# Four-layer stack of attention, latent attention, a state-space mixer and routed experts

A Trainium2 kernel in raw Bass, and a series of changes to it. Each change is traced through the code, then its result is given.

The kernel runs the layer string `AFSF` over 16 batches of 256 tokens kept in SBUF. Each attention layer is a software pipeline of slots with twelve steps: in slot c the prelude belongs to batch c, the score units to batches c - 1 and c - 2, the exponentials and value products to batches c - 2 and c - 3, and the projection to batch c - 3. Every engine walks the same step order, and `attention_slot` decides which batch and unit stands at each step. The eight PSUM banks are shared by hand: bank 6 carries transposes, projections and residual products, bank 7 projections, keys and the transposed maxima. Counting semaphores, most of them raised once or a fixed number of times per batch, order the engines.

## The inputs

The reference program's inputs, by name, type and shape:

~~~text
L0_attn_a_x: float32 [16, 256, 128]
L0_attn_a_Wqkv: float32 [128, 384]
L0_attn_a_bqkv: float32 [384]
L0_attn_a_Wproj: float32 [128, 128]
L0_attn_a_bproj: float32 [128]
L0_attn_b_ln_w: float32 [128]
L0_attn_b_ln_b: float32 [128]
L0_attn_b_W_in: float32 [128, 580]
L0_attn_b_dt_bias: float32 [4]
L0_attn_b_A_log: float32 [4]
L0_attn_b_D: float32 [4]
L0_attn_b_rms_w: float32 [256]
L0_attn_b_W_out: float32 [256, 128]
L0_ffn_norm1_w: float32 [128]
L0_ffn_norm2_w: float32 [128]
L0_ffn_Wq: float32 [128, 128]
L0_ffn_Wdkv: float32 [64, 128]
L0_ffn_Wuk: float32 [128, 64]
L0_ffn_Wuv: float32 [128, 64]
L0_ffn_Wo: float32 [128, 128]
L0_ffn_ln_g: float32 [64]
L0_ffn_ln_b: float32 [64]
L0_ffn_gate_w: float32 [4, 128]
L0_ffn_gate_b: float32 [4]
L0_ffn_W1: float32 [4, 512, 128]
L0_ffn_b1: float32 [4, 512]
L0_ffn_W2: float32 [4, 128, 512]
L0_ffn_b2: float32 [4, 128]
~~~

## The kernel

This version passes the check below. Parts that the changes do not touch are left out, as marked.

~~~python
from contextlib import ExitStack
import numpy as np
import concourse.bass as bass
from concourse import mybir
F32 = mybir.dt.float32
BF16 = mybir.dt.bfloat16
F16 = mybir.dt.float16
ALU = mybir.AluOpType
ACT = mybir.ActivationFunctionType
AX = mybir.AxisListType
P = 128
NB, T, C = 16, 256, 128
NT = T // P
H, HD = 16, 8
G, CL = 4, 4
LAT = 64
NE, DH = 4, 512
HC = DH // P
DI, DS, MH, MP = 256, 32, 4, 64
KQ = 6 * HD
KM = KQ + 3
UNITS = 12
VW, VPITCH = 3 * HD + 1, 3 * HD + 2
EXP_SHIFT = 8 * float(np.log(2.0))
SCALE = float(HD) ** -0.5
MASKED = -1e30
class Batch:
    def __init__(self, layer, x, residue, ring, count=NB):
        self.layer, self.x, self.ring, self.count = layer, x, ring, count
        self.m = residue % ring
        self.n = x + layer * count
        self.uses = len(range(self.m, count, ring))
        self.quot = None
    def first(self, d):
        return isinstance(self.x, int) and self.x < d
def batch(layer, it, c, ring, count=NB):
    b = Batch(layer, c if it is None else it * ring + c, c, ring, count)
    b.use = layer * b.uses + (c // ring if it is None else it + c // ring)
    b.it, b.c = it, c
    return b
def back(b, d):
    if b.first(d):
        return None
    return batch(b.layer, b.it, b.c - d, b.ring, b.count)
def done(b, d, per):
    if b.first(d):
        return b.layer * b.count * per or None
    return (b.n - d + 1) * per
def wait(eng, sem, value):
    if value is None or (isinstance(value, int) and value <= 0):
        return
    eng.wait_ge(sem, value)
def bf16_bits(v):
    return (np.ascontiguousarray(v, dtype=np.float32).view(np.uint32) >> 16).astype(np.uint16)
def constants():
# ... lines 56 to 61 left out
    for ok in (allowed_a, allowed_a.T, allowed_m, allowed_m.T):
        masks.append(np.tile(np.where(ok, 0.0, MASKED), (1, 4)))
# ... lines 64 to 83 left out
    return {
# ... lines 85 to 91 left out
        "c_rank": np.tile(np.arange(NE, 0, -1), (P, NE)).astype(f),
# ... lines 93 to 126 left out
def program(nc, x_in, w, out, layers="AFSF"):
    with ExitStack() as ctx:
        def sb(name, shape, dt=F32):
            return ctx.enter_context(nc.sbuf_tensor(name, shape, dt))
        def sem(name):
            return ctx.enter_context(nc.semaphore(name))
        bank = [ctx.enter_context(nc.psum_tensor(f"bank{i}", [P, 512], F32)) for i in range(8)]
        X = sb("X", [P, NB * T])
        X1 = sb("X1", [P, NB * T])
        W = {}
# ... lines 137 to 145 left out
        NBIAS = NE * C + C
# ... lines 147 to 155 left out
        XN = sb("XN", [P, 4 * P])
        HT = sb("HT", [P, 2, 512])
# ... lines 158 to 160 left out
        LN = sb("LN", [P, 2, LAT])
        LT = sb("LT", [LAT, T])
        roped = sb("roped", [P, 2, 512])
        RT = sb("RT", [P, 3, T])
        QKVG = sb("QKVG", [3 * HD * G, H * 64])
        VT = sb("VT", [P, T])
# ... lines 167 to 169 left out
        k_tiles = [sb(f"k_tile{i}", [P, H * T], BF16) for i in range(2)]
        def rows_of(tiles, m, lo, hi):
            base = 64 * (m % 2)
            return tiles[m // 2][base + lo:base + hi, :]
        VP = [sb(f"VP{i}", [P, NT * H * VPITCH], BF16) for i in range(3)]
        v_left = sb("v_left", [P, T])
        NM = sb("NM", [P, 3, H, 2])
        nm_rest = sb("nm_rest", [P, 2 * H])
        NMP = sb("NMP", [P, 3, 2 * H], BF16)
        NMT = sb("NMT", [6 * H, P], BF16)
        PR = sb("PR", [P, 4, 512])
        PH = sb("PH", [P, 4, 512], F16)
        PL = sb("PL", [P, 4, 512], F16)
        YS = sb("YS", [P, NT * H * HD])
        YO = sb("YO", [P, NT * H * HD])
        rec = sb("rec", [P, NT * H])
        exp_shift = sb("exp_shift", [P, 1])
        YT = sb("YT", [P, T])
# ... lines 188 to 190 left out
        LG = sb("LG", [P, 16])
        gmax = sb("gmax", [P, 2, 4])
        geq = sb("geq", [P, 2, 16])
        OH = sb("OH", [P, 2, 16])
        HID = [q[:, :].bitcast(F32).rearrange("p (c t) -> p c t", c=HC) for q in q_tiles]
        YE = sb("YE", [P, 2, 512])
        part_dram = nc.dram_tensor("part_dram", (3, 2, 3, HD, H, T), BF16).ap()
        a_dram = nc.dram_tensor("a_dram", (3, H, 3 * HD * G, 64), F32).ap()
# ... lines 199 to 207 left out
        S = {n: sem(n) for n in names}
# ... lines 209 to 213 left out
        N_LOADS = len(w)
        POOL_UNITS = (2, 5, 8, 11)
        Y_BANK = (5, 2)
        def xcols(b):
            return bass.ds(b.x * T, T)
        def xtile(b, t):
            return bass.ds(b.x * T + t * P, P)
        def tile_order(ap):
            return ap.rearrange("p (g x c) -> p x g c", g=G, x=NT)
        def settle(eng):
            eng.sem_inc(S["settled"], 1)
        def cnt(kind, b, a_per, m_per, k):
            if kind == "A":
                return b.x * a_per + k
            return NB * a_per + (b.n - NB) * m_per + k
        def dve_stats(dve, kind, b):
            wait(dve, S["rstd_steps"], cnt(kind, b, 2, 7, 0))
            wait(dve, S["x_normed"], cnt(kind, b, 2, 4, 0))
            for t in range(NT):
                dve.bn_stats(st[:, t, :], X[:, xtile(b, t)]).then_inc(S["x_bn"], 1)
            dve.wait_ge(S["x_bn"], b.n * 2 + 2)
            settle(dve)
            for t in range(NT):
                dve.bn_aggr(mv[:, t, :], st[:, t, :]).then_inc(S["x_moments"], 1)
        def dve_norm(dve, kind, b):
            dve.wait_ge(S["rstd_steps"], cnt(kind, b, 2, 7, 2 if kind == "A" else 7))
# ... lines 240 to 248 left out
        def dve_a_evac(dve, b):
            dve.wait_ge(S["a_proj"], b.x * 2 + 2)
            wait(dve, a_written[(b.m + 2) % 3], prev_use(b, 1, 16))
            for c in (2, 3):
                dve.tensor_scalar(QKVG[:, :].rearrange("p (t c) -> p c t", c=CL)[:, c, :],
                                  bank[6][0:96, (c - 2) * T:(c - 1) * T], W["a_b"][:, c:c + 1], None,
                                  ALU.add).then_inc(S["a_evac_dve"], 1)
        def dve_rope(dve, b, which):
            dve.wait_ge(S["q_ready" if which == 0 else "k_ready"], b.n - NB + 1)
            wait(dve, S["roped_sum"], (b.n - NB) * 2 + which)
            dve.tensor_tensor(roped[:, which, :], bank[7][:, :], W["c_rope"][:, :],
                              ALU.mult).then_inc(S["rope_product"], 1)
            dve.wait_ge(S["rope_product"], (b.n - NB) * 2 + which + 1)
            wait(dve, S["part_rest"], b.n * 2)
            wait(dve, S["part_hi"], b.n * 2)
# ... lines 264 to 283 left out
        def split_source(kind, op):
            return tile_order(RT[:, op, :]) if kind == "A" else RT[:, op, :]
        def as_source(kind, ap):
            return ap.rearrange("p (x g c) -> p x g c", g=G, x=NT) if kind == "A" else ap
# ... lines 288 to 294 left out
        def dve_max(dve, b, u):
            dve.wait_ge(S["scores_ready"], b.n * UNITS + u + 1)
            if u == 0:
                wait(dve, S["max_split"], done(b, 3, 4))
            q, j = u // 3, u % 3
            src = bank[3 + u % 2]
            if j < 2:
                h = 4 * q + 2 * j
                dve.tensor_reduce(NM[:, b.m, h:h + 2, 1], src[:, :].rearrange("p (h k) -> p h k", h=2),
                                  AX.X, ALU.max, negate=True).then_inc(S["score_maxed"], 1)
            else:
                dve.tensor_reduce(NM[:, b.m, 4 * q:4 * q + 4, 0], src[:, :].rearrange("p (h k) -> p h k", h=4),
                                  AX.X, ALU.max, negate=True).then_inc(S["score_maxed"], 1)
        def dve_v_rest(dve, kind, b):
            dve.wait_ge(S["v_hi"], b.n + 1)
            wait(dve, S["v_lo"], b.n)
            src = bank[6 if kind == "M" else 7][:, 0:T].rearrange("p (m d) -> p m d", d=HD)
            left = v_left[:, :].rearrange("p (m d) -> p m d", d=HD)
            dve.tensor_tensor(left, src, v_part(b, 0), ALU.subtract).then_inc(S["v_rest"], 1)
            dve.wait_ge(S["v_rest"], b.n + 1)
            dve.tensor_copy(v_part(b, 1), left).then_inc(S["v_mid"], 1)
        def exp_lo(eng, b, u):
            eng.wait_ge(S["exps_done"], b.n * UNITS + u + 1)
            pool = eng is nc.gpsimd
            if pool:
# ... lines 320 to 322 left out
        def wait_exp_lo(eng, b, u):
            mine = [v for v in range(UNITS) if (v in POOL_UNITS) == (u in POOL_UNITS)]
            eng.wait_ge(S["exp_lo_pool" if u in POOL_UNITS else "exp_lo_dve"], b.n * len(mine) + mine.index(u) + 1)
        def dve_y(dve, b):
            dve.wait_ge(S["pv_done"], (b.n + 1) * UNITS)
            wait(dve, S["y_normed"], b.n)
            for t in range(NT):
# ... lines 330 to 334 left out
            dve.wait_ge(S["y_summed"], b.n * 4 + 4)
            wait(dve, S["y_T"], b.n)
            dve.tensor_tensor(YO[:, :].rearrange("p (m d) -> p m d", d=HD),
                              YS[:, :].rearrange("p (m d) -> p m d", d=HD),
                              rec[:, :].unsqueeze(2).broadcast_to([P, NT * H, HD]),
                              ALU.mult).then_inc(S["y_normed"], 1)
        def dve_resid(dve, kind, b):
            dve.wait_ge(S["y_projected"], b.n + 1)
            dst = X if kind == "A" else X1
            dve.tensor_tensor(dst[:, xcols(b)], dst[:, xcols(b)], bank[6][:, T:2 * T],
                              ALU.add).then_inc(S["resid_added"], 1)
        def pool_rstd(pool, kind, b):
            pool.wait_ge(S["x_moments"], b.n * 2 + 2)
            s0 = cnt(kind, b, 2, 7, 0)
            wait(pool, S["x_normed"], cnt(kind, b, 2, 4, 0))
            rstd_chain(pool, S["rstd_steps"], s0, mv[:, 0:2, 1], rs, 2, kind != "A")
# ... lines 351 to 383 left out
        def pool_split(pool, b, op):
            pool.wait_ge(S["part_mid"], b.n * 2 + op + 1)
            wait(pool, parts_written[(b.m + 2) % 3], prev_use(b, 1, 96))
            settle(pool)
            pool.tensor_tensor(parts[:, op, 2, :], rest[:, op, :], parts[:, op, 1, :],
                               ALU.subtract).then_inc(S["part_lo"], 1)
        def pool_v_lo(pool, b):
            pool.wait_ge(S["v_mid"], b.n + 1)
            settle(pool)
            pool.tensor_tensor(v_part(b, 2), v_left[:, :].rearrange("p (m d) -> p m d", d=HD), v_part(b, 1),
                               ALU.subtract).then_inc(S["v_lo"], 1)
        def pool_a_v(pool, b):
            pool.wait_ge(a_loaded[b.m], b.use * 48 + 48)
            wait(pool, S["k_ready_a"], b.x)
            settle(pool)
            pool.tensor_copy(VT[:, :].rearrange("p (x g c) -> p x g c", g=G, x=NT),
                             tile_order(RT[:, 2, :])).then_inc(S["a_v_ordered"], 1)
        def pool_max_split(pool, b):
            nm = NM[:, b.m, :, :].rearrange("p h x -> p (h x)")
            pool.wait_ge(S["score_maxed"], (b.n + 1) * UNITS)
            wait(pool, S["max_T"], b.n)
            settle(pool)
            pool.tensor_copy(NMP[:, 0, :], nm).then_inc(S["max_split"], 1)
# ... lines 407 to 424 left out
        def act_a_evac(act, b):
            act.wait_ge(S["a_proj"], b.x * 2 + 1)
            wait(act, a_written[(b.m + 2) % 3], prev_use(b, 1, 16))
            for c in (0, 1):
                act.activation(QKVG[:, :].rearrange("p (t c) -> p c t", c=CL)[:, c, :],
                               bank[7][0:96, c * T:(c + 1) * T], ACT.Identity,
                               bias=W["a_b"][:, c:c + 1]).then_inc(S["a_evac_act"], 1)
        def act_latT(act, b):
            n = b.n - NB
            act.wait_ge(S["latT_psum"], n + 1)
            wait(act, S["v_ready"], n)
            act.activation(LT[:, :], bank[6][0:LAT, 0:T], ACT.Identity, scale=W["lat_cols"][:, 0:1],
                           bias=W["lat_cols"][:, 1:2]).then_inc(S["latT_ready"], 1)
        def act_v(act, kind, b):
            act.wait_ge(S["v_ready"] if kind == "M" else S["k_ready_a"], (b.n - NB if kind == "M" else b.x) + 1)
            wait(act, S["pv_done"], done(b, 3, UNITS))
            src = bank[6 if kind == "M" else 7][:, 0:T].rearrange("p (m d) -> p m d", d=HD)
            act.activation(v_part(b, 0), src, ACT.Copy).then_inc(S["v_hi"], 1)
        def act_split(act, kind, b, op):
            if kind == "A":
                act.wait_ge(a_loaded[b.m], b.use * 48 + 48)
            else:
                act.wait_ge(S["roped_sum"], (b.n - NB) * 2 + op + 1)
            wait(act, parts_written[(b.m + 2) % 3], prev_use(b, 1, 96))
            wait(act, S["part_rest"], b.n * 2)
            act.activation(as_source(kind, parts[:, op, 0, :]), split_source(kind, op),
                           ACT.Copy).then_inc(S["part_hi"], 1)
        def act_max_rows(act, b):
            act.wait_ge(S["max_T"], b.n + 1)
            wait(act, maxrow_landed[(b.m + 2) % 3], prev_use(b, 1, 16))
            act.activation(NMT[:, :], bank[7][0:6 * H, 0:P // 2].bitcast(BF16),
                           ACT.Copy).then_inc(S["max_rows"], 1)
            act.wait_ge(S["max_rows"], b.n + 1)
            act.dma_start(rows_of(q_tiles, b.m, KQ, KM).rearrange("p (n t) -> p n t", t=P),
                          NMT[:, :]).then_inc(maxrow_landed[b.m], 16)
        def act_exp(act, b, u):
            act.wait_ge(S["st_ready"], b.n * UNITS + u + 1)
            wait(act, S["pv_done"], b.n * UNITS + u - 3)
            act.activation(PH[:, u % 4, :], bank[u % 2][:, :], ACT.Exp, bias=exp_shift[:, :],
                           scale=SCALE).then_inc(S["exp_hi"], 1)
            act.activation(PR[:, u % 4, :], bank[u % 2][:, :], ACT.Exp, bias=exp_shift[:, :],
                           scale=SCALE).then_inc(S["exps_done"], 1)
        def act_y_T(act, kind, b):
            act.wait_ge(S["y_T"], b.n + 1)
            wait(act, S["y_projected"], b.n)
            for t in range(NT):
                src, dst = bank[6][:, T + t * P:T + (t + 1) * P], YT[:, t * P:(t + 1) * P]
                if kind == "A":
                    src = src.rearrange("p (g r c) -> p g r c", g=G, c=CL)
                    dst = dst.rearrange("p (r g c) -> p g r c", g=G, c=CL)
                act.activation(dst, src, ACT.Copy).then_inc(S["y_T_copied"], 1)
        def pe_T(pe, kind, b):
            pe.wait_ge(S["x_normed"], cnt(kind, b, 2, 4, 2))
            bank6_free(pe, kind, b)
            for t in range(NT):
                mm = pe.transpose(bank[6][:, t * P:(t + 1) * P], XN[:, t * P:(t + 1) * P], ident[:, :])
            mm.then_inc(S["xT_ready"], 1)
        def bank6_free(pe, kind, b):
            if kind == "A":
                wait(pe, S["a_evac_dve"], b.x * 2)
            else:
                wait(pe, S["v_rest"], b.n)
            wait(pe, S["resid_added"], done(b, 4, 1))
        def pe_a_proj(pe, b):
            pe.wait_ge(S["hT_ready"], b.n + 1)
            wait(pe, S["v_rest"], b.n)
            for c in range(CL):
                mm = pe.matmul(bank[7 if c < 2 else 6][0:96, (c % 2) * T:(c % 2 + 1) * T],
                               W["a_w"][:, c * 96:(c + 1) * 96], HT[:, 0, 0:T], start=True, stop=True)
                if c % 2:
                    mm.then_inc(S["a_proj"], 1)
        def pe_a_v(pe, b):
            pe.wait_ge(S["a_v_ordered"], b.x + 1)
            pe.wait_ge(S["a_evac_act"], b.x * 2 + 2)
            wait(pe, S["max_rows"], done(b, 2, 1))
            for t in range(NT):
                mm = pe.transpose(bank[7][:, t * P:(t + 1) * P], VT[:, t * P:(t + 1) * P], ident[:, :])
            mm.then_inc(S["k_ready_a"], 1)
        def pe_qlat(pe, b):
            n = b.n - NB
            pe.wait_ge(S["hT_ready"], b.n + 1)
            for t in range(NT):
                mm = pe.matmul(bank[6][:, t * LAT:(t + 1) * LAT], HT[:, 0, t * P:(t + 1) * P],
                               W["m_wdkv"][:, :], start=True, stop=True)
            mm.then_inc(S["lat_ready"], 1)
            wait(pe, S["rope_product"], n * 2)
            for r in range(2):
                mm = pe.matmul(bank[7][:, r * T:(r + 1) * T], W["m_wq"][:, r * P:(r + 1) * P], HT[:, 0, 0:T],
                               start=True, stop=True)
            mm.then_inc(S["q_ready"], 1)
        def pe_latT(pe, b):
            n = b.n - NB
            pe.wait_ge(S["lat_normed"], n * 2 + 2)
            settle(pe)
            for t in range(NT):
                mm = pe.transpose(bank[6][0:LAT, t * P:(t + 1) * P], LN[:, t, :], ident[:, :])
            mm.then_inc(S["latT_psum"], 1)
        def pe_kv(pe, b):
            n = b.n - NB
            pe.wait_ge(S["latT_ready"], n + 1)
            pe.wait_ge(S["rope_product"], n * 2 + 1)
            wait(pe, S["max_rows"], done(b, 2, 1))
            for r in range(2):
                mm = pe.matmul(bank[7][:, r * T:(r + 1) * T], W["m_wuk"][:, r * P:(r + 1) * P], LT[:, :],
                               start=True, stop=True)
            mm.then_inc(S["k_ready"], 1)
            for t in range(NT):
                mm = pe.matmul(bank[6][:, t * P:(t + 1) * P], LT[:, t * P:(t + 1) * P], W["m_wuv"][:, :],
                               start=True, stop=True)
            mm.then_inc(S["v_ready"], 1)
        def score_unit(pe, b, u, keys_out, mask, rows, dst, ready):
            q, j = u // 3, u % 3
            qp = rows_of(q_tiles, b.m, 0, rows).rearrange("p (h t) -> p h t", h=H)
            kp = rows_of(k_tiles, b.m, 0, rows).rearrange("p (h t) -> p h t", h=H)
            lhs, rhs = (kp, qp) if keys_out else (qp, kp)
            full, alone = (0, 1) if keys_out else (1, 0)
            if j < 2:
                for i in range(2):
                    h = 4 * q + 2 * j + i
                    pe.matmul(dst[:, i * T:(i + 1) * T], lhs[:, h, full * P:(full + 1) * P], rhs[:, h, :],
                              start=(i == 0), stop=False, skip_group_check=True)
                pe.matmul(dst[:, :].rearrange("p (i t) -> p i t", i=2)[:, :, full * P:(full + 1) * P],
                          identb[:, :], mask[:, 0:2 * P], start=False, stop=True,
                          skip_group_check=True).then_inc(ready, 1)
            else:
                for i in range(4):
                    h = 4 * q + i
                    pe.matmul(dst[:, i * P:(i + 1) * P], lhs[:, h, alone * P:(alone + 1) * P],
                              rhs[:, h, alone * P:(alone + 1) * P], start=(i == 0), stop=False,
                              skip_group_check=True)
                pe.matmul(dst[:, :], identb[:, :], mask, start=False, stop=True,
                          skip_group_check=True).then_inc(ready, 1)
        def masks(kind, keys_out):
            i = (0 if kind == "A" else 2) + keys_out
            return mask_tiles[:, i * 512:(i + 1) * 512]
        def pe_s(pe, kind, b, u):
            if u == 0:
                pe.wait_ge(qk_packed[b.m], b.use * 96 + 96)
            wait(pe, S["score_maxed"], b.n * UNITS + u - 1)
            score_unit(pe, b, u, 0, masks(kind, 0), KQ, bank[3 + u % 2], S["scores_ready"])
        def rope_count(b, ahead):
            n = (b.layer - 1) * NB
            if isinstance(b.x, int) and b.x + ahead >= NB:
                return (n + NB) * 2
            return (b.x + ahead + n) * 2 + 1
        def pe_max_T(pe, kind, b):
            pe.wait_ge(S["max_split"], b.n * 4 + 4)
            wait(pe, S["max_rows"], b.n)
            if kind == "A":
                pe.wait_ge(S["a_evac_act"], min2(b.x + 3, NB) * 2)
            else:
                pe.wait_ge(S["rope_product"], rope_count(b, 2))
            pe.transpose(bank[7][0:6 * H, 0:P // 2].bitcast(BF16),
                         NMP[:, :, :].rearrange("p a n -> p (a n)"), identb[:, :]).then_inc(S["max_T"], 1)
        def pe_st(pe, kind, b, u):
            if u == 0:
                pe.wait_ge(maxrow_landed[b.m], b.use * 16 + 16)
            wait(pe, S["exps_done"], b.n * UNITS + u - 1)
            score_unit(pe, b, u, 1, masks(kind, 1), KM, bank[u % 2], S["st_ready"])
        def v_part(b, i):
            return VP[b.m][:, :].rearrange("p (m c) -> p m c", c=VPITCH)[:, :, i * HD:(i + 1) * HD]
        def pe_pv(pe, b, u):
            if u == 0:
                pe.wait_ge(S["v_lo"], b.n + 1)
                wait(pe, S["y_summed"], b.n * 4)
            q, j = u // 3, u % 3
            def product(probs, cols, key_tile, h, query_tile, first=False):
                v = (key_tile * H + h) * VPITCH
                return pe.matmul(bank[Y_BANK[query_tile]][:, h * VPITCH:h * VPITCH + VW],
                                 probs[:, u % 4, cols * P:(cols + 1) * P], VP[b.m][:, v:v + VW],
                                 start=first, stop=False, skip_group_check=True)
            for probs in (PH, PL):
                if probs is PH:
                    pe.wait_ge(S["exp_hi"], b.n * UNITS + u + 1)
                else:
                    wait_exp_lo(pe, b, u)
                first = u == 0 and probs is PH
                if j < 2:
                    for i in range(2):
                        for t in range(NT):
                            mm = product(probs, 2 * i + t, 0, 4 * q + 2 * j + i, t, first and i == 0)
                else:
                    for i in range(4):
                        mm = product(probs, i, 1, 4 * q + i, 1)
            mm.then_inc(S["pv_done"], 1)
        def pe_y_T(pe, kind, b):
            pe.wait_ge(S["y_normed"], b.n + 1)
            if kind == "A":
                pe.wait_ge(S["a_evac_dve"], min2(b.x + 4, NB) * 2)
            else:
                pe.wait_ge(S["v_rest"], b.layer * NB + min2(b.x + 4, NB))
            wait(pe, S["resid_added"], b.n)
            for t in range(NT):
                mm = pe.transpose(bank[6][:, T + t * P:T + (t + 1) * P], YO[:, t * P:(t + 1) * P], ident[:, :])
            mm.then_inc(S["y_T"], 1)
        def pe_project(pe, kind, b):
            pe.wait_ge(S["y_T_copied"], b.n * 2 + 2)
            for t in range(NT):
                dst = bank[6][:, T + t * P:T + (t + 1) * P]
                if kind == "A":
                    pe.matmul(dst, ones3[:, :], bias_parts[:, NE * C:], start=(t == 0),
                              stop=False, skip_group_check=True)
                mm = pe.matmul(dst, YT[:, t * P:(t + 1) * P],
                               W["a_wo" if kind == "A" else "m_wo"][:, :], start=(kind != "A" and t == 0),
                               stop=True, skip_group_check=True)
            mm.then_inc(S["y_projected"], 1)
        def min2(a, b):
            return min(a, b) if isinstance(a, int) else a
        def prev_use(b, d, per):
            p = back(b, d)
            if p is None:
                return None
            return p.use * per + per
        def sp_a(sp, b):
            sp.wait_ge(S["a_evac_act"], b.x * 2 + 2)
            sp.wait_ge(S["a_evac_dve"], b.x * 2 + 2)
            sp.dma_start(a_dram[b.m].rearrange("h r t -> r h t"),
                         QKVG[:, :].rearrange("r (h t) -> r h t", h=H)).then_inc(a_written[b.m], 16)
# ... lines 643 to 648 left out
        def sp_parts(sp, b, op):
            sp.wait_ge(S["part_lo"], b.n * 2 + op + 1)
            for i in range(3):
                sp.dma_start(part_dram[b.m, op, i].rearrange("d h t -> h d t"),
                             parts[:, op, i, :]).then_inc(parts_written[b.m], 16)
        def sp_pack(sp, b):
            sp.wait_ge(parts_written[b.m], b.use * 96 + 96)
            settle(sp)
            wait(sp, S["st_ready"], done(b, 3, UNITS))
            settle(sp)
            flat = part_dram[b.m].rearrange("o i d h t -> o i d (h t)")
            row = 0
            for i in range(3):
                n = 3 - i
                sp.dma_start(rows_of(q_tiles, b.m, row, row + n * HD),
                             flat[0, i:i + 1].broadcast_to([n, HD, H * T])).then_inc(qk_packed[b.m], 16)
                sp.dma_start(rows_of(k_tiles, b.m, row, row + n * HD), flat[1, 0:n]).then_inc(qk_packed[b.m], 16)
                row += n * HD
        def attention_slot(kind, at):
            prelude = PRELUDE[kind]
            order = []
            def add(step, d, u=0):
                if at(d) is not None:
                    order.append((step, at(d), u))
            def unit(step, g, d):
                add(step, d if g >= 0 else d + 1, g % UNITS)
            for u in range(UNITS):
                unit("st", u - EX, 2)
                unit("lo", u - EX - 1, 2)
                for step, d in OTHERS.get(u, ()):
                    add(step, d)
                for step in prelude.get(u, ()):
                    add(step, 0)
                unit("s", u - S_AT, 1)
                if u == S_AT - 1:
                    add("max", 2)
                unit("pv", u - EX - 2, 2)
                if u == EX + 1:
                    add("y", 3)
            return order
        EX, S_AT = 7, 3
        OTHERS = {4: [("max_T", 2)], 10: [("y_T", 3)], 11: [("project", 3)]}
        PRELUDE = {"M": {0: ["stats"], 1: ["norm"], 2: ["T"], 3: ["proj"], 5: ["latnorm", "latT"], 6: ["split0"],
                         7: ["kv"], 9: ["split1", "pack"]},
                   "A": {0: ["stats"], 1: ["norm"], 2: ["T"], 3: ["proj"],
                         9: ["kv", "split0"], 10: ["split1", "pack"]}}
        def attention(eng, part, kind, layer):
            def slot(it, c):
                at = lambda d: None if it is None and not 0 <= c - d < NB else batch(layer, it, c - d, 3)
                for step, b, u in attention_slot(kind, at):
                    part(eng, kind, step, b, u)
            for c in range(3):
                slot(None, c)
            with eng.Fori(0, (NB - 4) // 3) as it:
                for c in range(3, 6):
                    slot(it, c)
            for c in range(NB - 1, NB + 3):
                slot(None, c)
        def dve_part(dve, kind, step, b, u):
            if step == "stats":
                dve_stats(dve, kind, b)
            elif step == "norm":
                dve_norm(dve, kind, b)
            elif step == "proj" and kind == "A":
                dve_a_evac(dve, b)
            elif step == "proj":
                dve_lat_stats(dve, b)
                dve_rope(dve, b, 0)
            elif step == "latnorm" and kind == "M":
                dve_lat_norm(dve, b)
            elif step == "kv":
                if kind == "M":
                    dve_rope(dve, b, 1)
                dve_v_rest(dve, kind, b)
            elif step == "lo" and u not in POOL_UNITS:
                exp_lo(dve, b, u)
            elif step in ("split0", "split1"):
                dve_split(dve, kind, b, int(step[-1]))
            elif step == "s":
                dve_max(dve, b, u)
            elif step == "y":
                dve_y(dve, b)
            elif step == "project":
                dve_resid(dve, kind, b)
        def pool_part(pool, kind, step, b, u):
            if step == "stats":
                pool_rstd(pool, kind, b)
            elif step == "proj" and kind == "M":
                pool_lat_rstd(pool, b)
            elif step == "kv":
# ... lines 739 to 741 left out
            elif step in ("split0", "split1"):
                pool_split(pool, b, int(step[-1]))
            elif step == "max":
                pool_max_split(pool, b)
            elif step == "lo" and u in POOL_UNITS:
                exp_lo(pool, b, u)
        def act_part(act, kind, step, b, u):
            if step == "T":
                act_hT(act, kind, b)
            elif step == "proj" and kind == "A":
                act_a_evac(act, b)
            elif step == "latT" and kind == "M":
                act_latT(act, b)
            elif step == "kv":
                act_v(act, kind, b)
            elif step in ("split0", "split1"):
                act_split(act, kind, b, int(step[-1]))
            elif step == "max_T":
                act_max_rows(act, b)
            elif step == "st":
                act_exp(act, b, u)
            elif step == "y_T":
                act_y_T(act, kind, b)
        def pe_part(pe, kind, step, b, u):
            if step == "T":
                pe_T(pe, kind, b)
            elif step == "proj":
                pe_a_proj(pe, b) if kind == "A" else pe_qlat(pe, b)
            elif step == "latT" and kind == "M":
                pe_latT(pe, b)
            elif step == "kv":
# ... lines 773 to 793 left out
        NU = NB // 2
        HID_BANK = (0, 1, 2, 5)
        def e_cols(b, t=None):
            return bass.ds(b.x * 2 * T, 2 * T) if t is None else bass.ds(b.x * 2 * T + t * P, P)
        def dve_e_stats(dve, b):
            wait(dve, S["e_rstd"], b.n * 4)
            for t in range(4):
                dve.bn_stats(st[:, t, :], X1[:, e_cols(b, t)]).then_inc(S["e_bn"], 1)
            dve.wait_ge(S["e_bn"], b.n * 4 + 4)
            settle(dve)
            for t in range(4):
                dve.bn_aggr(mv[:, t, :], st[:, t, :]).then_inc(S["e_moments"], 1)
        def pool_e_rstd(pool, b):
            s, v = S["e_rstd"], b.n * 4
# ... lines 808 to 821 left out
        def dve_e_norm(dve, b):
            dve.wait_ge(S["e_rstd"], b.n * 4 + 4)
            wait(dve, S["e_xT"], b.n)
            for t in range(4):
                dve.tensor_scalar(XN[:, t * P:(t + 1) * P], X1[:, e_cols(b, t)], rs[:, 3, t:t + 1], None,
                                  ALU.mult).then_inc(S["e_normed"], 1)
        def pe_e_T(pe, b):
            pe.wait_ge(S["e_normed"], b.n * 4 + 4)
            wait(pe, S["e_hT"], b.n)
            for t in range(4):
                mm = pe.transpose(bank[6][:, t * P:(t + 1) * P], XN[:, t * P:(t + 1) * P], ident[:, :])
            mm.then_inc(S["e_xT"], 1)
        def act_e_hT(act, b):
            act.wait_ge(S["e_xT"], b.n + 1)
            wait(act, S["hid_ready"], done(b, 2, NE * HC))
            act.activation(HT[:, b.m, :], bank[6][:, :], ACT.Identity,
                           scale=W["cols"][:, 1:2]).then_inc(S["e_hT"], 1)
# ... lines 839 to 845 left out
        def dve_e_route(dve, b):
# ... lines 847 to 849 left out
            dve.wait_ge(S["e_logits"], b.n + 1)
            wait(dve, S["ye_masked"], done(b, 2, NE))
            dve.tensor_tensor(LG[:, :], bank[7][:, 0:16], W["rows"][:, 0:16], ALU.add).then_inc(s, 1)
            dve.wait_ge(s, v + 1)
            dve.tensor_reduce(gmax[:, 0, :], grp(LG[:, :]), AX.X, ALU.max).then_inc(s, 1)
            dve.wait_ge(s, v + 2)
            dve.tensor_tensor(grp(geq[:, 0, :]), grp(LG[:, :]), wide(gmax[:, 0, :]), ALU.is_equal).then_inc(s, 1)
            dve.wait_ge(s, v + 3)
            dve.tensor_tensor(geq[:, 1, :], geq[:, 0, :], W["c_rank"][:, :], ALU.mult).then_inc(s, 1)
            dve.wait_ge(s, v + 4)
            dve.tensor_reduce(gmax[:, 1, :], grp(geq[:, 1, :]), AX.X, ALU.max).then_inc(s, 1)
            dve.wait_ge(s, v + 5)
            dve.tensor_tensor(grp(OH[:, b.m, :]), grp(geq[:, 1, :]), wide(gmax[:, 1, :]), ALU.is_equal).then_inc(s, 1)
# ... lines 863 to 870 left out
        def e_evac(eng, b, e, odd):
            for i in range(odd, HC, 2):
# ... lines 873 to 876 left out
                if odd:
                    eng.tensor_scalar(dst, src, bias, 0.0, ALU.add, ALU.max).then_inc(S["hid_dve"], 1)
                else:
                    eng.activation(dst, src, ACT.Relu, bias=bias).then_inc(S["hid_act"], 1)
# ... lines 881 to 912 left out
        def sp_out(sp, b):
            sp.wait_ge(S["ye_added"], (b.n + 1) * NE)
            sp.dma_start(out[bass.ds(b.x * 2 * T, 2 * T), :].rearrange("(t p) c -> p t c", p=P),
                         X[:, e_cols(b)].rearrange("p (t c) -> p t c", c=C)).then_inc(S["out_done"], 16)
        def expert_slot(part, eng, pre, b):
            def do(step, x, e=0):
                if x is not None:
                    part(eng, step, x, e)
# ... lines 921 to 932 left out
            do("out", b)
        def experts(eng, part, layer):
            def slot(it, c):
                at = lambda d: None if it is None and not 0 <= c - d < NU else batch(layer, it, c - d, 2, NU)
                expert_slot(part, eng, at(0), at(1))
# ... lines 938 to 955 left out
        def act_e_part(act, step, b, e):
            if step == "T":
                act_e_hT(act, b)
            elif step == "hid":
                e_evac(act, b, e, 0)
        def pool_e_part(pool, step, b, e):
            if step == "stats":
                pool_e_rstd(pool, b)
            elif step == "y":
                pool_e_add(pool, b, e)
# ... lines 966 to 974 left out
        def sp_e_part(sp, step, b, e):
            if step == "out" and b.layer == last_e and layers[-1] == "F":
                sp_out(sp, b)
        AD = sb("AD", [P, 2, NT * MH])
        dts = sb("dts", [P, 10, NT * MH])
        YN = sb("YN", [P, NT, DI])
        f32 = lambda t: t[:, :].bitcast(F32)
        SZ = f32(k_tiles[0]).rearrange("p (m t c) -> p m t c", m=2, t=NT)
        XD = f32(k_tiles[1])[:, 0:2 * NT * DI].rearrange("p (m t c) -> p m t c", m=2, t=NT)
        GM = f32(k_tiles[1])[:, 2 * NT * DI:2 * NT * DI + 6 * P].rearrange("p (m c) -> p m c", m=2)
        R0, R1 = f32(q_tiles[0])[:, 0:MH * T], f32(q_tiles[0])[:, MH * T:MH * (T + P)]
        L0, L1 = f32(q_tiles[1])[:, 0:MH * T], f32(q_tiles[1])[:, MH * T:MH * (T + P)]
        PRF = PR[:, :, :].rearrange("p a t -> p (a t)")
        M0, M1 = PRF[:, 0:MH * T], PRF[:, MH * T:MH * (T + P)]
        EZ = roped
        EB = rest[0:DS, :, :].rearrange("p a t -> p (a t)")
        BCS, BSIN = YE[0:DS, 0, :], YE[0:DS, 1, :]
        BCR, BCOS = QKVG[0:DS, 0:2 * T], QKVG[0:DS, 2 * T:4 * T]
        Y3 = RT[:, 0:2, :]
        YNT = parts[:, :, :, :].rearrange("p a b t -> p (a b t)").bitcast(F32)[:, 0:2 * T]
        DT, DT_STEPS = 9, 18
# ... lines 996 to 999 left out
        def dve_s_stats(dve, b):
            wait(dve, S["s_normed"], b.n * 5)
            for t in range(NT):
                dve.bn_stats(st[:, t, :], X[:, xtile(b, t)]).then_inc(S["s_bn"], 1)
            dve.wait_ge(S["s_bn"], b.n * 2 + 2)
            settle(dve)
            for t in range(NT):
                dve.bn_aggr(mv[:, t, :], st[:, t, :]).then_inc(S["s_moments"], 1)
        def pool_s_rstd(pool, b):
            pool.wait_ge(S["s_moments"], b.n * 2 + 2)
            rstd_chain(pool, S["s_rstd"], b.n * 7, mv[:, 0:2, 1], rs, 2, True)
# ... lines 1011 to 1027 left out
        def act_s_hT(act, b):
            act.wait_ge(S["s_xT"], b.n + 1)
            wait(act, S["s_dt_ready"], b.n)
            act.activation(HT[:, 0, 0:T], bank[6][:, 0:T], ACT.Identity, scale=W["cols"][:, 2:3],
                           bias=W["cols"][:, 3:4]).then_inc(S["s_hT"], 1)
# ... lines 1033 to 1065 left out
        def pe_s_rot(pe, b):
            pe.wait_ge(S["s_bcs"], b.n * 3 + 3)
            wait(pe, S["s_gm"], b.n)
            settle(pe)
            pe.matmul(bank[7][0:DS, :], W["c_turn"][:, :], BCS, start=True, stop=True).then_inc(S["s_rot"], 1)
        def pool_s_cos(pool, b):
            pool.wait_ge(S["s_bcs"], b.n * 3 + 3)
            wait(pool, S["s_bcr"], b.n * 2)
            settle(pool)
            pool.tensor_tensor(BCOS, BCS, W["c_rope_s"][:, 0:2 * T], ALU.mult).then_inc(S["s_bcos"], 1)
# ... lines 1076 to 1082 left out
        def pe_s_g(pe, b):
            pe.wait_ge(S["s_bcr"], b.n * 2 + 2)
            pe.matmul(bank[7][:, 0:T], BCR[:, 0:P], BCR[:, T:2 * T], start=True, stop=True)
            pe.matmul(bank[7][:, T:T + P], BCR[:, P:T], BCR[:, T + P:2 * T], start=True,
                      stop=True).then_inc(S["s_g"], 1)
        def dve_s_gm(dve, b):
            dve.wait_ge(S["s_g"], b.n + 1)
            wait(dve, S["s_m"], done(b, 2, 2))
            dve.tensor_tensor(GM[:, b.m, :], bank[7][:, 0:3 * P], W["c_upto"][:, :], ALU.mult).then_inc(S["s_gm"], 1)
        def dve_s_dt(dve, b, second):
            s, v = S["s_dt"], b.n * DT_STEPS
            x, neg, mag, u, den, ratio, sq, poly, pos, dt = (dts[:, k, :] for k in range(10))
            def step(k, ins):
                ins.then_inc(s, 1)
                dve.wait_ge(s, v + k)
# ... lines 1098 to 1114 left out
            step(17, dve.scalar_tensor_tensor(dt, poly, 2.0, pos, ALU.mult, ALU.add))
            wait(dve, S["s_r"], done(b, 2, 2))
            step(18, dve.tensor_tensor(AD[:, b.m, :].rearrange("p (t h) -> p t h", t=NT),
                                       dt.rearrange("p (t h) -> p t h", t=NT),
                                       a_neg[:, :].unsqueeze(1).broadcast_to([P, NT, MH]), ALU.mult))
        def act_s_dt(act, b):
            act.wait_ge(S["s_dt"], b.n * DT_STEPS + 3)
            act.activation(dts[:, 3, :], dts[:, 2, :], ACT.Exp, scale=-1.0).then_inc(S["s_u"], 1)
        def dve_s_silu(dve, b, t):
            s, v = S["s_silu"], b.n * 6 + 3 * t
            dve.wait_ge(S["s_ez"], b.n * 2 + t + 1)
            if t == 0:
                wait(dve, S["s_ysum"], done(b, 2, 4))
            dve.tensor_scalar(EZ[:, t, :], EZ[:, t, :], 1.0, None, ALU.add).then_inc(s, 1)
            dve.wait_ge(s, v + 1)
# ... lines 1130 to 1132 left out
        def pool_s_xd(pool, b):
            pool.wait_ge(S["s_silu"], b.n * 6 + 6)
            pool.wait_ge(S["s_dt"], b.n * DT_STEPS + 17)
            wait(pool, S["s_y"], done(b, 2, 1))
            heads = lambda ap: ap.rearrange("p (h c) -> p h c", h=MH)
            for t in range(NT):
# ... lines 1139 to 1169 left out
        def act_s_l(act, b):
            wait(act, S["s_m"], b.n * 2)
            for i, dst in enumerate((L0[:, 0:2 * T], L0[:, 2 * T:4 * T], L1)):
                act.wait_ge(S["s_seg"], b.n * 3 + i + 1)
                act.activation(dst, bank[3 + i][:, :], ACT.Exp).then_inc(S["s_l"], 1)
# ... lines 1175 to 1227 left out
        def dve_s_yn(dve, b):
            dve.wait_ge(S["s_yr"], b.n * 4 + 4)
            wait(dve, S["s_yT"], b.n)
            for t in range(NT):
                dve.tensor_scalar(YN[:, t, :], Y3[:, t, :], yrs[:, 3, t:t + 1], None, ALU.mult).then_inc(S["s_yn"], 1)
# ... lines 1233 to 1239 left out
        def act_s_yT(act, b):
            act.wait_ge(S["s_yT"], b.n + 1)
            wait(act, S["s_out"], b.n)
            for half in range(2):
                act.activation(YNT[:, half * T:(half + 1) * T], bank[5][:, half * T:(half + 1) * T], ACT.Identity,
                               scale=W["cols"][:, 4 + half:5 + half]).then_inc(S["s_yTe"], 1)
# ... lines 1246 to 1253 left out
        def dve_s_resid(dve, b):
            dve.wait_ge(S["s_out"], b.n + 1)
            dve.tensor_tensor(X[:, xcols(b)], X[:, xcols(b)], bank[5][:, 0:T], ALU.add).then_inc(S["s_resid_added"], 1)
        yrs = sb("yrs", [P, 4, 2])
        MIXER_ORDER = (("pre", "stats"), ("main", "seg"), ("pre", "norm"), ("pre", "proj"), ("pre", "exps"),
# ... lines 1259 to 1338 left out
        def sp_s_part(sp, step, b):
            pass
        def before(eng, i):
# ... lines 1342 to 1358 left out
            else:
                eng.wait_ge(S["resid_added"], NB)
        def ones_rows(eng, n):
            for i in range(3):
                eng.memset(rows_of(k_tiles, i, 32, 64), 1.0).then_inc(S["ones_rows"], 1)
                eng.wait_ge(S["ones_rows"], n + i + 1)
        def run(eng, att, exp, mix):
            f = 0
            for i, kind in enumerate(layers):
# ... lines 1368 to 1370 left out
                elif kind == "F":
                    attention(eng, att, "M", f + 1)
                    eng.wait_ge(S["resid_added"], (f + 2) * NB)
                    experts(eng, exp, f)
                    f += 1
# ... lines 1376 to 1433 left out
        def _(act):
            act.wait_ge(S["loaded"], 16 * N_LOADS)
            act.wait_ge(S["bias_split"], 7)
            act.activation(a_neg[:, :], W["rows"][:, 24:28], ACT.Exp).then_inc(S["bias_split"], 1)
            run(act, act_part, act_e_part, act_s_part)
        @block.tensor
        def _(pe):
            run(pe, pe_part, pe_e_part, pe_s_part)
LAYERS = "AFSF"
INPUTS = ["L0_attn_a_x"]
def kernel(**inputs):
# ... lines 1445 to 1451 left out
    aps = {k: nc.dram_tensor(k, v.shape, mybir.dt.from_np(v.dtype), kind="ExternalInput").ap()
           for k, v in arrays.items()}
    out = nc.dram_tensor("out", (NB * T, C), F32, kind="ExternalOutput").ap()
# ... lines 1455 to 1459 left out
~~~

## The check

Each version is built for the chip and then run in the instruction-level simulator with its race detector on. The run must end, and the outputs must be finite and agree with the reference within bounds. A version can fail by a data race (a PSUM bank conflict among them), a semaphore race, a deadlock, NaN or inf, wrong values, a read of memory that it has not written, or a refusal by the build. The simulator fills memory that was never written with NaN and refuses most reads of bytes that still belong to an earlier tile.

## Change 1, to the kernel above

~~~diff
--- before.py
+++ after.py
@@ -609,11 +609,7 @@
             mm.then_inc(S["pv_done"], 1)
         def pe_y_T(pe, kind, b):
             pe.wait_ge(S["y_normed"], b.n + 1)
-            if kind == "A":
-                pe.wait_ge(S["a_evac_dve"], min2(b.x + 4, NB) * 2)
-            else:
-                pe.wait_ge(S["v_rest"], b.layer * NB + min2(b.x + 4, NB))
-            wait(pe, S["resid_added"], b.n)
+            pe.wait_ge(S["max_rows"], b.layer * NB + min2(b.x + 2, NB))
             for t in range(NT):
                 mm = pe.transpose(bank[6][:, T + t * P:T + (t + 1) * P], YO[:, t * P:(t + 1) * P], ident[:, :])
             mm.then_inc(S["y_T"], 1)
~~~

The change replaces the waits of `pe_y_T` on `a_evac_dve`, `v_rest` and `resid_added` with one wait on `max_rows`. Two things are to be checked: whether the reads of `bank[6]` by `dve_a_evac`, `dve_v_rest` and `dve_resid` have finished before `pe_y_T` writes there, and whether `max_rows` can reach the awaited count in every slot without first needing that `pe_y_T`.

`pe_y_T` of batch x stands at step 10 of slot x + 3. It keeps `pe.wait_ge(S["y_normed"], b.n + 1)`, answered by the last multiply of `dve_y` at step 8. On VectorE `dve_a_evac` of batch x + 3 stands at step 3, `dve_v_rest` of an M layer at step 7, and `dve_resid` of batch x - 1 at step 11 of slot x + 2. All precede that multiply, and the Trainium skill's page "PSUM — Partial Sum Buffer" gives VectorE a strict FIFO queue. The `y_normed` increment therefore covers all three reads. In an A layer `dve_v_rest` reads bank 7.

The new count covers batches 0 to x + 1 of the layer. `act_max_rows` of batch x + 1 runs at step 4 of slot x + 3. At step 7 `pe_st` unit 0 of that batch already waits for `maxrow_landed`, whose DMA ScalarE issues behind its own wait on `max_rows`. For x = 15 the count is clamped to 16, reached in slot 17. Inside the loop x ends at 11, so the unclamped count ends at 13. No wait needs its own `pe_y_T`.

Verdict: it passes the check.

Result: the version passed the check.

## Change 2, to the kernel above

~~~diff
--- before.py
+++ after.py
@@ -484,7 +484,6 @@
                 wait(pe, S["a_evac_dve"], b.x * 2)
             else:
                 wait(pe, S["v_rest"], b.n)
-            wait(pe, S["resid_added"], done(b, 4, 1))
         def pe_a_proj(pe, b):
             pe.wait_ge(S["hT_ready"], b.n + 1)
             wait(pe, S["v_rest"], b.n)
~~~

The change removes the wait on `resid_added` from `bank6_free`, which `pe_T` calls before its transposes. Two things are to be checked: whether `dve_resid` of four batches earlier has read `bank[6]` columns `T` to `2 * T` before `pe_a_proj` overwrites them, and whether `pe_T` in both layer kinds writes `bank[6]` only when no `dve_resid` is still reading that bank.

For `c = 3` `pe_a_proj` of batch x writes columns 256 to 511 of `bank[6]` at step 3 of slot x. `dve_resid` of batch x - 4 reads them at step 11 of slot x - 1, where `project` precedes the `s` step, so VectorE's next work is `dve_max` unit 8 of batch x - 2. Take x = 4: at step 1 of slot 4 `pe_s` issues unit 10 of batch 2 and waits for `score_maxed` at 2 * 12 + 10 - 1 = 33, which is units 0 to 8 of batch 2. VectorE is strict FIFO, so the add of batch 0 ended before count 33, two steps ahead of the projection.

Both entries of `PRELUDE` hold `2: ["T"]`, so `pe_T` comes one step after that `pe_s` in either kind and inherits its wait. The following add, of batch x - 3, waits for `y_projected`, which TensorE raises at step 11 of slot x, behind `pe_T`. Layer 0 has no add before slot 3. At later layers the printed waits `eng.wait_ge(S["resid_added"], NB)` in `before` and `(f + 2) * NB` in `run` stand between layers.

Verdict: it passes the check.

Result: the version passed the check.

## Change 3, to the kernel above

~~~diff
--- before.py
+++ after.py
@@ -452,7 +452,7 @@
         def act_max_rows(act, b):
             act.wait_ge(S["max_T"], b.n + 1)
             wait(act, maxrow_landed[(b.m + 2) % 3], prev_use(b, 1, 16))
-            act.activation(NMT[:, :], bank[7][0:6 * H, 0:P // 2].bitcast(BF16),
+            act.activation(NMT[:, :], bank[6][0:6 * H, T:T + P // 2].bitcast(BF16),
                            ACT.Copy).then_inc(S["max_rows"], 1)
             act.wait_ge(S["max_rows"], b.n + 1)
             act.dma_start(rows_of(q_tiles, b.m, KQ, KM).rearrange("p (n t) -> p n t", t=P),
@@ -686,8 +686,8 @@
                 if u == EX + 1:
                     add("y", 3)
             return order
-        EX, S_AT = 7, 3
-        OTHERS = {4: [("max_T", 2)], 10: [("y_T", 3)], 11: [("project", 3)]}
+        EX, S_AT = 7, 4
+        OTHERS = {6: [("max_T", 2)], 10: [("y_T", 3)], 11: [("project", 3)]}
         PRELUDE = {"M": {0: ["stats"], 1: ["norm"], 2: ["T"], 3: ["proj"], 5: ["latnorm", "latT"], 6: ["split0"],
                          7: ["kv"], 9: ["split1", "pack"]},
                    "A": {0: ["stats"], 1: ["norm"], 2: ["T"], 3: ["proj"],
~~~

The change makes `act_max_rows` read `bank[6]` from column `T`, and moves the `s` and `max` steps one unit later and `max_T` two. Two things are to be checked: whether the waits of `pe_max_T` and `pe_kv` can all be met in the new step order, and whether the columns `act_max_rows` reads hold what `pe_max_T` transposed for that batch.

`pe_max_T` of batch x now stands at step 6 of slot x + 2. The twelfth maximum and `max` fall at step 3. In an A layer the last awaited `a_evac_act` comes from step 3; in an M layer `rope_count(b, 2)` is reached by the query product of `dve_rope` at step 3. `pe_kv` of batch x + 2, at step 7, needs `max_rows` through batch x, raised at step 6. Every awaited count lies ahead of its wait.

The transpose writes `bank[7][0:6 * H, 0:P // 2]`, while ScalarE reads columns 256 to 319 of `bank[6]`. In slot 2 these hold fp32 sums of batch 2, written by the `c = 3` matmul of `pe_a_proj` at step 3. The read is ordered: `dve_a_evac` precedes the twelfth maximum in VectorE's FIFO, and `max_T` follows that maximum.

`bitcast(BF16)` cuts 96 * 64 = 6144 words into 12288 halves. The lower half of an fp32 word is sixteen mantissa bits, and read as bf16 it is NaN or infinite when eight given bits are all one. For arbitrary mantissas that is about 6144 / 256 = 24 elements, so `act_max_rows` takes non-finite input.

Verdict: it produces NaN or inf.

Result: the version produced NaN or inf.

~~~text
NonfiniteError: bank6 has 22 nan elements, 0.17903645833333331%
~~~

## Change 4, to the kernel above

~~~diff
--- before.py
+++ after.py
@@ -670,24 +670,29 @@
             def add(step, d, u=0):
                 if at(d) is not None:
                     order.append((step, at(d), u))
-            def unit(step, g, d):
-                add(step, d if g >= 0 else d + 1, g % UNITS)
+            def unit(step, g):
+                add(step, 2 if g >= 0 else 3, g % UNITS)
             for u in range(UNITS):
-                unit("st", u - EX, 2)
-                unit("lo", u - EX - 1, 2)
-                for step, d in OTHERS.get(u, ()):
-                    add(step, d)
+                unit("st", u - EX)
+                unit("lo", u - EX - 1)
+                if u == 0:
+                    add("max_T", 2)
+                if u == EX + 2:
+                    add("y_T", 3)
+                if u == EX + 3:
+                    add("project", 3)
                 for step in prelude.get(u, ()):
                     add(step, 0)
-                unit("s", u - S_AT, 1)
-                if u == S_AT - 1:
-                    add("max", 2)
-                unit("pv", u - EX - 2, 2)
+                if S_AT <= u < S_AT + UNITS // 2:
+                    add("s", 1, 2 * (u - S_AT))
+                    add("s", 1, 2 * (u - S_AT) + 1)
+                if u == S_AT + UNITS // 2 - 1:
+                    add("max", 1)
+                unit("pv", u - EX - 2)
                 if u == EX + 1:
                     add("y", 3)
             return order
-        EX, S_AT = 7, 3
-        OTHERS = {4: [("max_T", 2)], 10: [("y_T", 3)], 11: [("project", 3)]}
+        EX, S_AT = 2, 5
         PRELUDE = {"M": {0: ["stats"], 1: ["norm"], 2: ["T"], 3: ["proj"], 5: ["latnorm", "latT"], 6: ["split0"],
                          7: ["kv"], 9: ["split1", "pack"]},
                    "A": {0: ["stats"], 1: ["norm"], 2: ["T"], 3: ["proj"],
~~~

The change reschedules the attention slot: score units run two per step, `max` follows in the same slot, and `max_T`, `st`, `pv`, `y_T` and `project` move earlier. Two things are to be checked: whether the `a_evac_act` and `rope_product` counts awaited by `pe_max_T` come from steps ahead of it, and whether the `v_rest` count awaited by `pe_y_T` does too.

`max_T` of batch x stands at step 0 of slot x + 2, while `proj` stays at step 3. In slot 2 `pe_max_T` of batch 0 waits for `min2(b.x + 3, NB) * 2` = 6 of `a_evac_act`. `act_a_evac` adds two per batch, so batches 0 and 1 have given 4; the rest belongs to batch 2 at step 3. At step 0 ScalarE meets `act_max_rows` of batch 0 first, whose `act.wait_ge(S["max_T"], b.n + 1)` needs 1 while the count is 0.

TensorE waits for ScalarE's step 3, and ScalarE waits for TensorE's step 0: the circle is closed. Batch 2's evacuation also needs `a_proj` at 5, from `pe_a_proj` behind the same transpose. In M layers `rope_count(b, 2)` likewise asks for a product of step 3, fed by `pe_qlat` of step 3.

`pe_y_T` moves to step 4. In an A layer `a_evac_dve` comes from step 3. In an M layer the `v_rest` of batch x + 3 comes from step 7, behind `v_hi` and the `v_ready` of `pe_kv`, so it too would hang. `layers="AFSF"` starts with A, so slot 2 of layer 0 deadlocks first.

Verdict: it deadlocks.

Result: the version deadlocked.

~~~text
DeadlockException: Deadlock detected!
simulate(): machine quiescent with 15 timeline(s) still parked — deadlock:
  Core 0: ACT waits for PE, PE waits for ACT.
  The program has branches, so an instruction said to be still to come may never run.
  Core 0: ACT is stuck at I-7676 (Activation, kernel.py:455): max_T (Sem110) is 0 and must be >= 1. PE I-10316 (Matmult, kernel.py:577) would add 1, but PE is stuck at it; 20 more instructions would add to it.
  Core 0: PE is stuck at I-10316 (Matmult, kernel.py:577): a_evac_act (Sem152) is 4 and must be >= 6. ACT I-7690 (Activation, kernel.py:429) would add 1, but comes 9 instructions after I-7676, where ACT is stuck; 9 more instructions would add to it.
[cut]
~~~
